# Inverse-transform matmul on plain fp32 operands, with removal of its hi/lo split and a re-interleaving of the Scalar, Vector and Tensor engine steps

A Trainium2 kernel in raw Bass, reviewed for correctness before it was run.

## The reference

~~~python
import numpy as np
import jax
import jax.numpy as jnp
def _softmax(x, axis=-1):
    return jax.nn.softmax(x, axis=axis)
def _gelu(x):
    return jax.nn.gelu(x, approximate=True)
def _silu(x):
    return jax.nn.silu(x)
def _sigmoid(x):
    return jax.nn.sigmoid(x)
def _layernorm(x, axis=-1, eps=1e-05):
    m = jnp.mean(x, axis=axis, keepdims=True)
    v = jnp.var(x, axis=axis, keepdims=True)
    return (x - m) / jnp.sqrt(v + eps)
def _scatter_add(tgt, idx, src, axis=0):
    return tgt.at[idx].add(src)
def _segment_sum(src, seg, n):
    return jax.ops.segment_sum(src, seg, n)
kernel_name = 'mk_vit_tower_d1_tok_img768_r4_7ef2d5'
def setup_inputs(seed: int=0):
    np.random.seed(seed)
    _w = jnp.asarray
    def _rec_inputs():
        import jax
        import jax.numpy as jnp
        _rk = jax.random.key(seed)
        x = -0.00016672 + 0.999947 * jax.random.normal(jax.random.fold_in(_rk, 1), (64, 224, 224, 3), jnp.float32)
        return x
    x = _rec_inputs()
    def _L0_tok_setup():
        import jax, jax.numpy as jnp
        import numpy as np
        PATCH = 16
        EMBED = 192
        key = jax.random.key(seed)
        k1, k2 = jax.random.split(key)
        images = jax.random.normal(k1, (64, 96, 96, 3), dtype=jnp.float32)
        patch_dim = PATCH * PATCH * 3
        W = jax.random.normal(k2, (patch_dim, EMBED), dtype=jnp.float32) * patch_dim ** (-0.5)
        b = jnp.zeros((EMBED,), dtype=jnp.float32)
        return {'images': images, 'W': W, 'b': b}
    _L0_tok_all = _L0_tok_setup()
    _L0_tok_in = {k: v for k, v in _L0_tok_all.items() if k in ('W', 'b')}
    del _L0_tok_all
    def _L0_attn_setup():
        import jax, jax.numpy as jnp
        import numpy as np
        DIM = 192
        NUM_HEADS = 12
        HEAD_DIM = DIM // NUM_HEADS
        key = jax.random.key(seed)
        k_x, k_a, k_v, k_p, k_b = jax.random.split(key, 5)
        B, N = (4, 512)
        s = 0.02
        return {'x': jax.random.normal(k_x, (B, N, DIM), dtype=jnp.float32), 'W_A': jax.random.normal(k_a, (DIM, NUM_HEADS), dtype=jnp.float32) * s, 'W_V': jax.random.normal(k_v, (DIM, DIM), dtype=jnp.float32) * s, 'W_proj': jax.random.normal(k_p, (DIM, DIM), dtype=jnp.float32) * s, 'b_proj': jax.random.normal(k_b, (DIM,), dtype=jnp.float32) * s}
    _L0_attn_all = _L0_attn_setup()
    _L0_attn_in = {k: v for k, v in _L0_attn_all.items() if k in ('W_A', 'W_V', 'W_proj', 'b_proj')}
    del _L0_attn_all
    def _L0_ffn_setup():
        import jax, jax.numpy as jnp
        import numpy as np
        EPS = 1e-06
        def l2_normalize(x, axis):
            norm = jnp.sqrt(jnp.square(x).sum(axis=axis, keepdims=True))
            return x * (1.0 / (norm + EPS))
        key = jax.random.key(seed)
        ks = jax.random.split(key, 8)
        b, m, d = (32, 256, 192)
        n, p = (8, 4)
        h = d // 8
        X = jax.random.normal(ks[0], (b, m, d), dtype=jnp.float32)
        std_slot = float(np.sqrt(2.0 / (d + n * p)))
        slot_params = jax.random.normal(ks[1], (d, n, p), dtype=jnp.float32) * std_slot
        scale = jnp.ones((), dtype=jnp.float32)
        W_down = jax.random.normal(ks[2], (n, d, h), dtype=jnp.float32) * float(np.sqrt(1.0 / d))
        b_down = jnp.zeros((n, h), dtype=jnp.float32)
        W_up = jax.random.normal(ks[3], (n, h, d), dtype=jnp.float32) * float(np.sqrt(1.0 / h))
        b_up = jnp.zeros((n, d), dtype=jnp.float32)
        return {'X': X, 'slot_params': slot_params, 'scale': scale, 'W_down': W_down, 'b_down': b_down, 'W_up': W_up, 'b_up': b_up}
    _L0_ffn_all = _L0_ffn_setup()
    _L0_ffn_in = {k: v for k, v in _L0_ffn_all.items() if k in ('slot_params', 'scale', 'W_down', 'b_down', 'W_up', 'b_up')}
    del _L0_ffn_all
    return {'x': x, 'L0_tok_W': _L0_tok_in['W'], 'L0_tok_b': _L0_tok_in['b'], 'L0_attn_W_A': _L0_attn_in['W_A'], 'L0_attn_W_V': _L0_attn_in['W_V'], 'L0_attn_W_proj': _L0_attn_in['W_proj'], 'L0_attn_b_proj': _L0_attn_in['b_proj'], 'L0_ffn_slot_params': _L0_ffn_in['slot_params'], 'L0_ffn_scale': _L0_ffn_in['scale'], 'L0_ffn_W_down': _L0_ffn_in['W_down'], 'L0_ffn_b_down': _L0_ffn_in['b_down'], 'L0_ffn_W_up': _L0_ffn_in['W_up'], 'L0_ffn_b_up': _L0_ffn_in['b_up']}
def reference(x, L0_tok_W, L0_tok_b, L0_attn_W_A, L0_attn_W_V, L0_attn_W_proj, L0_attn_b_proj, L0_ffn_slot_params, L0_ffn_scale, L0_ffn_W_down, L0_ffn_b_down, L0_ffn_W_up, L0_ffn_b_up):
    import jax
    import jax.numpy as jnp
    def _L0_tok_ref(images, W, b):
        import jax, jax.numpy as jnp
        import numpy as np
        PATCH = 16
        EMBED = 192
        B, H, Wd, C = images.shape
        p = PATCH
        hp, wp = (H // p, Wd // p)
        x = images.reshape(B, hp, p, wp, p, C)
        x = x.transpose(0, 1, 3, 2, 4, 5)
        x = x.reshape(B, hp * wp, p * p * C)
        return jnp.einsum('bnd,de->bne', x, W) + b
    def _L0_attn_ref(x, W_A, W_V, W_proj, b_proj):
        import jax, jax.numpy as jnp
        import numpy as np
        DIM = 192
        NUM_HEADS = 12
        HEAD_DIM = DIM // NUM_HEADS
        B, N, C = x.shape
        h, hd = (NUM_HEADS, HEAD_DIM)
        z = jnp.einsum('bnc,ch->bhn', x, W_A)
        z_star = jax.nn.softmax(z, axis=-1)
        pos = jnp.arange(N)
        idx = (pos[None, :] - pos[:, None]) % N
        roll = z_star[:, :, idx] / N
        V = jnp.einsum('bnc,cd->bnd', x, W_V).reshape(B, N, h, hd).transpose(0, 2, 1, 3)
        out = jnp.einsum('bhij,bhjd->bhid', roll, V)
        out = out.transpose(0, 2, 1, 3).reshape(B, N, C)
        out = jnp.einsum('bnc,cd->bnd', out, W_proj) + b_proj
        return out
    def _L0_ffn_ref(X, slot_params, scale, W_down, b_down, W_up, b_up):
        import jax, jax.numpy as jnp
        import numpy as np
        EPS = 1e-06
        def l2_normalize(x, axis):
            norm = jnp.sqrt(jnp.square(x).sum(axis=axis, keepdims=True))
            return x * (1.0 / (norm + EPS))
        b, m, d = X.shape
        _, n, p = slot_params.shape
        Xn = l2_normalize(X, axis=-1)
        sp = l2_normalize(slot_params, axis=1) * scale
        logits = jnp.einsum('bmd,dnp->bmnp', Xn, sp)
        D = jax.nn.softmax(logits, axis=1)
        C = jax.nn.softmax(logits.reshape(b, m, n * p), axis=2).reshape(b, m, n, p)
        X_tilde = jnp.einsum('bmd,bmnp->bnpd', Xn, D)
        H = jax.nn.gelu(jnp.einsum('bnpd,ndh->bnph', X_tilde, W_down) + b_down[None, :, None, :], approximate=False)
        Y_tilde = jnp.einsum('bnph,nhd->bnpd', H, W_up) + b_up[None, :, None, :]
        Y = jnp.einsum('bnpd,bmnp->bmd', Y_tilde, C)
        return Y
    h = _L0_tok_ref(x, L0_tok_W, L0_tok_b)
    h = h + _L0_attn_ref(_layernorm(h, axis=-1), L0_attn_W_A, L0_attn_W_V, L0_attn_W_proj, L0_attn_b_proj)
    h = h + _L0_ffn_ref(_layernorm(h, axis=-1), L0_ffn_slot_params, L0_ffn_scale, L0_ffn_W_down, L0_ffn_b_down, L0_ffn_W_up, L0_ffn_b_up)
    return h
_drawn_inputs = setup_inputs
def setup_inputs(seed=0):
    import zlib
    import numpy as np
    out = dict(_drawn_inputs(seed))
    spreads = {'L0_tok_b': (0.0, 0.1), 'L0_ffn_b_down': (0.0, 0.421), 'L0_ffn_b_up': (0.0, 0.301)}
    factors = {'L0_attn_W_A': 54.408,
     'L0_attn_W_V': 51.064,
     'L0_attn_W_proj': 51.713,
     'L0_attn_b_proj': 2.949,
     'L0_ffn_slot_params': 8.0,
     'L0_ffn_W_down': 8.0,
     'L0_ffn_W_up': 3.023}
    for name, (base, spread) in spreads.items():
        noise = np.random.default_rng([zlib.crc32(name.encode()), seed]).standard_normal(out[name].shape)
        drawn = base * np.exp(spread * noise) if base else spread * noise
        out[name] = jnp.asarray(drawn.astype(out[name].dtype))
    for name, factor in factors.items():
        out[name] = (out[name] * factor).astype(out[name].dtype)
    return out
~~~

## The kernel before

This version passed the check below.

Parts that the change does not touch are left out, as marked.

~~~python
import numpy as np
from contextlib import ExitStack
import concourse.bass as bass
from concourse import mybir
from concourse.alu_op_type import AluOpType as ALU
F32 = mybir.dt.float32
F32R = mybir.dt.float32r
ACT = mybir.ActivationFunctionType
AX = mybir.AxisListType
IMAGES, SIDE, PATCH, COLORS = 64, 224, 16, 3
GRID = SIDE // PATCH
TOK = GRID * GRID
HALF = TOK // 2
QTR = HALF // 2
DIM = 192
CH = DIM // 2
PIX = PATCH * COLORS
PDIM = PATCH * PIX
KQ = PDIM // 128
HEADS = 12
HD = DIM // HEADS
GI = 8
GROUPS = IMAGES // GI
GROWS = GI * GRID
QI = 4
NE, NP = 8, 4
SLOTS = NE * NP
HID = DIM // 8
J_ACT = 4
J_VEC = GRID - J_ACT
# ... lines 31 to 61 left out
def build(nc, x, tok_W, tok_b, W_A, W_V, W_proj, b_proj, slot_params, scale, W_down, b_down, W_up,
          b_up, t_ident, t_forward, t_inverse, t_heads, t_mask, t_one, out):
    ctx = ExitStack()
    with ctx:
        def sb(name, shape, dtype=F32):
            return ctx.enter_context(nc.sbuf_tensor(name, shape, dtype))
        def sb_parts(name, shape):
            return [sb(name + part, shape, F32R) for part in ("_hi", "_lo")]
        def sem(name):
            return ctx.enter_context(nc.semaphore(name))
        ident = sb("ident", [128, 128])
        fwd = sb("fwd", [HALF, 2, HALF])
        inv = sb("inv", [HALF, 2, TOK])
        headb = sb("headb", [HALF, 2, 3, HALF])
        mask = sb("mask", [128, 2, SLOTS])
        one = sb("one", [128, 1])
        w_tok = sb("w_tok", [128, KQ, DIM])
        b_tok = sb("b_tok", [GROWS, DIM])
        w_a = sb("w_a", [CH, 2, 32])
        w_v = sb("w_v", [CH, 2, DIM])
        w_p = sb("w_p", [CH + 1, 2, DIM])
        w_v_parts = sb_parts("w_v", [CH, 2, DIM])
        w_p_parts = sb_parts("w_p", [CH + 1, 2, DIM])
        inv_parts = sb_parts("inv", [HALF, 2, TOK])
        slots = sb("slots", [CH, 2, SLOTS])
        slots_sq = sb("slots_sq", [CH, 2, SLOTS])
        slot_norm = sb("slot_norm", [CH, 4, 2, NP])
        slots_n = sb("slots_n", [CH, 2, SLOTS])
        scale_c = sb("scale_c", [CH, 1])
        halves = sb("halves", [128, 2, 2, QI])
        neg_halves = sb("neg_halves", [128, 2, QI])
        w_dn = sb("w_dn", [CH, 2, NE, 32])
        w_up = sb("w_up", [128, 2, DIM])
        b_dn = sb("b_dn", [128, 2])
        x_raw = [sb(f"x_raw{i}", [GROWS, PATCH, GRID // 2 * PIX]) for i in range(2)]
        x_pat = [sb(f"x_pat{i}", [GROWS, PDIM]) for i in range(2)]
# ... lines 98 to 107 left out
        spec = [sb(f"spec{i}", [CH, 2, TOK]) for i in range(QI)]
        spec_parts = [sb_parts(f"spec{i}", [CH, 2, TOK]) for i in range(QI)]
        zh = sb("zh", [128, TOK])
        zh_t = sb("zh_t", [HALF, 2, 128])
        z_e = sb("z_e", [128, TOK])
        z_n = sb("z_n", [128, TOK])
        z_m = sb("z_m", [128, 3])
        z_t = sb("z_t", [HALF, 2, 128])
        coef = sb("coef", [HALF, 4, QI, HEADS])
        v_own = [sb(f"v_own{i}", [HALF, 2, DIM]) for i in range(2)]
        v_cross = [sb(f"v_cross{i}", [HALF, 2, DIM]) for i in range(2)]
        u_spec = [sb(f"u_spec{i}", [HALF, 2, DIM]) for i in range(2)]
        u_parts = [sb_parts(f"u_spec{i}", [HALF, 2, DIM]) for i in range(2)]
        mix_parts = [sb_parts(f"mix_t{i}", [CH + 1, 2, TOK]) for i in range(2)]
        st2 = sb("st2", [HALF, 2, QI, 6])
        sm2 = sb("sm2", [HALF, 8, 2, QI])
        xn = sb("xn", [HALF, QI, 2, DIM])
        xn_t = [sb(f"xn_t{i}", [CH, 2, TOK]) for i in range(2)]
        lg = sb("lg", [128, TOK])
        d_e = sb("d_e", [128, TOK])
        d_m = sb("d_m", [128, 3])
        d_t = sb("d_t", [HALF, 2, 128])
        c_s = sb("c_s", [HALF, 2 * QI, SLOTS])
        c_e = sb("c_e", [HALF, 2 * QI, SLOTS])
        c_n = sb("c_n", [HALF, 2 * QI, SLOTS])
# ... lines 133 to 141 left out
        bank = [ctx.enter_context(nc.psum_tensor(f"bank{i}", [128, 512], F32)) for i in range(8)]
        TR, HB, P, F = bank[0], bank[1], bank[2:6], bank[6:8]
# ... lines 144 to 153 left out
        s_xt = sem("s_xt")
        s_tok = sem("s_tok")
        s_rows = sem("s_rows")
        s_h = [sem(f"s_hq{i}") for i in range(2)]
        s_var = sem("s_var")
        s_rstd = sem("s_rstd")
        s_xln = sem("s_xln")
        s_sd = sem("s_sd")
        s_A = sem("s_A")
        s_spec = sem("s_spec")
        s_spec_lo = sem("s_spec_lo")
        s_parts = sem("s_parts")
        s_u_hi = sem("s_u_hi")
        s_u_lo = sem("s_u_lo")
        s_mix_lo = sem("s_mix_lo")
        s_zp = sem("s_zp")
        s_za = sem("s_za")
        s_zv = sem("s_zv")
        s_B = sem("s_B")
        s_v = sem("s_v")
        s_u = sem("s_u")
        s_E = sem("s_E")
        s_mix = sem("s_mix")
        s_D = sem("s_D")
        s_h1 = sem("s_h1")
        s_var2 = sem("s_var2")
# ... lines 180 to 232 left out
        N_CONST = 16 * (len(consts) + len(padded))
# ... lines 234 to 299 left out
        def _(pool):
            for t in (w_a, w_dn, w_up, b_dn, y_blk):
                nc.gpsimd.memset(t[...], 0.0)
            nc.gpsimd.memset(halves[:, :, :, :], 0.5)
            nc.gpsimd.memset(neg_halves[:, :, :], -0.5).then_inc(s_pool, 1)
            pool.wait_ge(s_pool, 1)
            nc.gpsimd.memset(w_p[CH:CH + 1, 0, :], 0.0)
            nc.gpsimd.memset(mix_parts[0][0][CH:CH + 1, :, :].bitcast(F32), 1.0)
            nc.gpsimd.memset(mix_parts[1][0][CH:CH + 1, :, :].bitcast(F32), 1.0).then_inc(s_zero, 1)
            def halves_sums(g, q):
                quad = 2 * g + q
                pool.wait_ge(s_var, quad + 1)
                nc.gpsimd.tensor_tensor(sm[:, 1, :, :], sm[:, 3, :, :], neg_halves[0:HALF, :, :],
                                        ALU.pow).then_inc(s_rstd, 1)
                for i in range(QI):
                    pool.wait_ge(s_xln, quad * QI + i + 1)
                    if not isinstance(quad, int) or quad > 0:
                        pool.wait_ge(s_A, quad * QI + i - 3)
                    a = xln[i]
                    nc.gpsimd.tensor_tensor(sumdif[i][:, 0, :], a[:, 0, :], a[:, 1, :], ALU.add)
                    nc.gpsimd.tensor_tensor(sumdif[i][:, 1, :], a[:, 0, :], a[:, 1, :],
                                            ALU.subtract).then_inc(s_sd, 1)
            def roots(quad):
                pool.wait_ge(s_var2, quad + 1)
                nc.gpsimd.tensor_tensor(sm2[:, 5:7, :, :], sm2[:, 2:4, :, :], halves[0:HALF, :, :, :],
                                        ALU.pow).then_inc(s_root, 1)
            def spectra_low(quad):
                for i in range(QI):
                    b = quad * QI + i
                    pool.wait_ge(s_spec, b + 1)
                    if not isinstance(quad, int) or quad > 0:
                        pool.wait_ge(s_B, b - 3)
                    hi, lo = spec_parts[i]
                    nc.gpsimd.tensor_tensor(lo[:, :, :], spec[i][:, :, :], hi[:, :, :].bitcast(F32),
                                            ALU.subtract).then_inc(s_spec_lo, 1)
            def spectra_sums(quad):
                for i in range(QI):
                    b = quad * QI + i
                    pool.wait_ge(s_v, b + 1)
                    nc.gpsimd.tensor_tensor(u_spec[i % 2][:, :, :], v_own[i % 2][:, :, :], v_cross[i % 2][:, :, :],
                                            ALU.add).then_inc(s_u, 1)
                    hi, lo = u_parts[i % 2]
                    pool.wait_ge(s_u_hi, b + 1)
                    nc.gpsimd.tensor_tensor(lo[:, :, :], u_spec[i % 2][:, :, :], hi[:, :, :].bitcast(F32),
                                            ALU.subtract).then_inc(s_u_lo, 1)
            def group(g, before, after):
                if before:
                    roots(2 * g - 1)
                spectra_low(2 * g)
                halves_sums(g, 1)
                spectra_sums(2 * g)
                roots(2 * g)
                spectra_low(2 * g + 1)
                spectra_sums(2 * g + 1)
                if after:
                    halves_sums(g + 1, 0)
            halves_sums(0, 0)
            pool.wait_ge(s_zero, 1)
            pool.wait_ge(s_ready, 2)
            nc.gpsimd.tensor_tensor(slot_norm[:, 1], slot_norm[:, 0], halves[0:CH, 0, :, :], ALU.pow).then_inc(s_ready, 1)
            group(0, False, True)
            with pool.Fori(1, GROUPS - 1) as g:
                group(g, True, True)
            group(GROUPS - 1, True, False)
            roots(2 * GROUPS - 1)
        @block.scalar
        def _(act):
            def x_evac(g, j, halves=(0, 1), start=False):
                n = g * GRID + j
                for i in halves:
                    if i == 0 and (j >= 2 or not isinstance(g, int) or g > 0):
                        act.wait_ge(s_tok, n - 1)
                    act.wait_ge(s_tr, 2 * n + i + 1)
                    src = (TR, F[0])[i] if start else TR
                    nc.scalar.copy(x_t[j % 2][:, 3 * i:3 * i + 3, :],
                                   src[:, 0:3 * GROWS].rearrange("p (q m) -> p q m", q=3)).then_inc(s_xt, 1)
            def patches(g, j):
                if isinstance(g, int) and g == 0:
                    act.wait_ge((s_x_first, s_x[0])[j // 2], 16)
                elif j == 0:
                    act.wait_ge(s_x[0], 16 * g + 16)
                nc.scalar.copy(x_pat[j % 2][:, :].rearrange("p (r c) -> p r c", r=PATCH),
                               x_raw[0][:, :, j * PIX:(j + 1) * PIX]).then_inc(s_pat_a, 1)
            def two_halves(bk, parts, n):
                return bk[0:parts, 0:2 * n].rearrange("p (c k) -> p c k", c=2)
            def spectra(quad, i):
                act.wait_ge(s_A, quad * QI + i + 1)
                src = P[i % 2][0:CH, 0:2 * TOK].rearrange("p (s k) -> p s k", s=2)
                nc.scalar.copy(spec[i][:, :, :], src)
                nc.scalar.copy(spec_parts[i][0][:, :, :], src).then_inc(s_spec, 1)
            def head_step(quad, step):
                act.wait_ge(s_zp, quad * 5 + step + 1)
                if step == 0:
                    nc.scalar.copy(zh[:, :], P[0][:, 0:TOK]).then_inc(s_za, 1)
                elif step == 1:
                    nc.scalar.copy(zh_t[:, :, :], two_halves(P[1], HALF, 128)).then_inc(s_za, 1)
                elif step == 2:
                    act.wait_ge(s_zv, quad * 2 + 1)
                    nc.scalar.activation(z_e[:, :], P[0][:, 0:TOK], ACT.Exp, bias=z_m[:, 0:1],
                                         accum_out=z_m[:, 1:2]).then_inc(s_za, 1)
                elif step == 3:
                    nc.scalar.copy(z_t[:, :, :], two_halves(P[1], HALF, 128)).then_inc(s_za, 1)
                else:
                    c = P[0][0:HALF, 0:3 * QI * HEADS].rearrange("p (k b h) -> p k b h", k=3, b=QI)
                    nc.scalar.copy(coef[:, 0:3, :, :], c)
                    nc.scalar.mul(coef[:, 3, :, :], c[:, 2], -1.0).then_inc(s_za, 1)
            def u_high(quad, i):
                b = quad * QI + i
                act.wait_ge(s_u, b + 1)
                if i >= 2 or not isinstance(quad, int) or quad > 0:
                    act.wait_ge(s_E, b - 1)
                nc.scalar.copy(u_parts[i % 2][0][:, :, :], u_spec[i % 2][:, :, :]).then_inc(s_u_hi, 1)
            def mixed(quad, i):
                b = quad * QI + i
                act.wait_ge(s_E, b + 1)
                if i >= 2 or not isinstance(quad, int) or quad > 0:
                    act.wait_ge(s_D, b - 1)
                nc.scalar.copy(mix_parts[i % 2][0][0:CH, :, :], two_halves(P[2], CH, TOK)).then_inc(s_mix, 1)
            def xn_evac(quad, i):
                act.wait_ge(s_X, quad * QI + i + 1)
                nc.scalar.copy(xn_t[i % 2][:, :, :], two_halves(F[i % 2], CH, TOK)).then_inc(s_xnt, 1)
            def logits_copy(quad):
                act.wait_ge(s_L, quad + 1)
                nc.scalar.copy(lg[:, :], P[3][:, 0:TOK]).then_inc(s_la, 1)
            def dispatch_exp(quad):
                act.wait_ge(s_lmax, quad + 1)
                nc.scalar.activation(d_e[:, :], P[3][:, 0:TOK], ACT.Exp, bias=d_m[:, 0:1],
                                     accum_out=d_m[:, 1:2]).then_inc(s_la, 1)
            def dispatch_evac(quad):
                act.wait_ge(s_DT, quad + 1)
                nc.scalar.copy(d_t[:, :, :], two_halves(F[1], HALF, 128)).then_inc(s_dt, 1)
            def combine_exp(quad):
                act.wait_ge(s_csub, quad + 1)
                nc.scalar.activation(c_e[:, :, :], c_s[:, :, :], ACT.Exp).then_inc(s_cexp, 1)
            def combine_evac(quad):
                act.wait_ge(s_CT, quad + 1)
                nc.scalar.copy(c_t[:, :, :], two_halves(F[0], 128, HALF)).then_inc(s_ct, 1)
            def slots_evac(quad):
                act.wait_ge(s_XST, quad + 1)
                nc.scalar.copy(xs_t[:, :, :, :, :].rearrange("p s b n m -> p s (b n m)"),
                               two_halves(P[3], CH, 128)).then_inc(s_xst, 1)
            def gelu(quad):
                act.wait_ge(s_DN, quad + 1)
                for i in range(2):
                    last = nc.scalar.activation(hid[:, i, :], F[1][:, i * QI * NP:(i + 1) * QI * NP], ACT.Gelu,
                                                bias=b_dn[:, i:i + 1])
                last.then_inc(s_gelu, 1)
            def y_evac(quad):
                act.wait_ge(s_UP, quad + 1)
                for b in range(QI):
                    at = slice(32 * b, 32 * b + 32)
                    last = nc.scalar.copy(y_blk[at, b, :], F[1][at, 0:DIM])
                last.then_inc(s_yb, 1)
            def step(g, q, tok, att=True, ffn=True, early=0):
                quad, behind = 2 * g + q, 2 * g + q - 1
                def done(slot):
                    return slot < early
                def embed(slot, halves=(0, 1), early=False):
                    j = (0, 9)[q] + slot
                    if done(slot) and not early:
                        return
                    if tok and j < GRID:
                        x_evac(g + 1, j, halves)
                        if j + 2 < J_ACT and 1 in halves:
                            patches(g + 1, j + 2)
                def at(f, *a):
                    if att:
                        f(quad, *a)
                def ex(f, *a):
                    if ffn:
                        f(behind, *a)
                if q == 0 and tok:
                    patches(g + 1, 0)
                if early:
                    patches(g + 1, 1)
                for slot in range(early):
                    embed(slot, early=True)
                if q == 1:
                    embed(0)
                at(spectra, 0)
                at(spectra, 1)
                if q == 0:
                    embed(0, (0,))
                at(spectra, 2)
                if q == 0 and tok and not early:
                    patches(g + 1, 1)
                at(spectra, 3)
                if q == 0:
                    embed(0, (1,))
                embed(1)
                at(head_step, 0)
                ex(xn_evac, 0)
                ex(xn_evac, 1)
                embed(2, (0,))
                ex(xn_evac, 2)
                embed(2, (1,))
                ex(xn_evac, 3)
                at(head_step, 1)
                ex(logits_copy)
                embed(3)
                ex(dispatch_exp)
                at(head_step, 2)
                embed(4)
                ex(combine_exp)
                ex(dispatch_evac)
                at(head_step, 3)
                embed(5)
                at(head_step, 4)
                ex(combine_evac)
                ex(slots_evac)
                ex(gelu)
                embed(6)
                at(u_high, 0)
                at(u_high, 1)
                at(mixed, 0)
                ex(y_evac)
                at(u_high, 2)
                at(mixed, 1)
                if q == 0:
                    embed(7)
                at(u_high, 3)
                at(mixed, 2)
                if q == 0:
                    embed(8)
                at(mixed, 3)
            for j in range(2):
                patches(0, j)
            for j in range(GRID):
                x_evac(0, j, start=True)
                if j + 2 < J_ACT:
                    patches(0, j + 2)
            act.wait_ge(s_const, N_CONST)
            step(0, 0, True, ffn=False, early=4)
            step(0, 1, True)
            with act.Fori(1, GROUPS - 1) as g:
                step(g, 0, True)
                step(g, 1, True)
# ... lines 537 to 540 left out
        def _(dve):
            LINKS = {"norm": (s_vn, 3), "heads": (s_vh, 1), "experts": (s_vf, 11)}
            linked = {}
            def link(ins, quad, part):
                own, each = LINKS[part]
                linked[part] = linked.get(part, 0) % each + 1
                ins.then_inc(own, 1)
                dve.wait_ge(own, quad * each + linked[part])
            def patches(g, j):
                n = g * GRID + j
                s, w = j // 7, j % 7
# ... lines 552 to 556 left out
            def rows(g, j, start=False):
# ... lines 558 to 563 left out
                nc.vector.tensor_tensor(dst[:, j, :], src[0:GROWS, 0:DIM], b_tok[:, :],
                                        ALU.add).then_inc(s_rows, 1)
            def moments(stats, m, quad, part):
                me, mo = stats[:, :, :, 1], stats[:, :, :, 4]
                nc.vector.tensor_tensor(m[:, 0, :, :], me, mo, ALU.add)
# ... lines 569 to 574 left out
            def norm_stats(g, q):
# ... lines 576 to 582 left out
                nc.vector.scalar_tensor_tensor(sm[:, 3, :, :], sm[:, 2, :, :], LN_EPS, sm[:, 4, :, :],
                                               ALU.add, ALU.add).then_inc(s_var, 1)
            def norm(g, q, i):
                quad = 2 * g + q
                if i == 0:
# ... lines 588 to 601 left out
            def products(quad, i):
                b = quad * QI + i
                dve.wait_ge(s_B, b + 1)
                if i >= 2 or not isinstance(quad, int) or quad > 0:
                    dve.wait_ge(s_u, b - 1)
                v = P[i % 2][0:HALF, 0:2 * DIM].rearrange("p (s h d) -> p s h d", s=2, d=HD)
                for dst, c0 in ((v_own, 0), (v_cross, 2)):
# ... lines 609 to 611 left out
                last.then_inc(s_v, 1)
            def mixed_low(quad, i):
                dve.wait_ge(s_mix, quad * QI + i + 1)
                hi, lo = mix_parts[i % 2]
                nc.vector.tensor_tensor(lo[0:CH, :, :], P[2][0:CH, 0:2 * TOK].rearrange("p (c k) -> p c k", c=2),
                                        hi[0:CH, :, :].bitcast(F32), ALU.subtract).then_inc(s_mix_lo, 1)
            def residual(quad, i, q):
                b = quad * QI + i
                dve.wait_ge(s_D, b + 1)
# ... lines 621 to 651 left out
            def combine_sub(quad):
                dve.wait_ge(s_LT, quad + 1)
                l_t = F[0][0:HALF, 0:256].rearrange("p (k s) -> p k s", s=SLOTS)
                link(nc.vector.tensor_reduce(c_m[:, 0, :], l_t, AX.X, ALU.max), quad, "experts")
                nc.vector.tensor_tensor(c_s[:, :, :], l_t, spread(c_m[:, 0, :]), ALU.subtract).then_inc(s_csub, 1)
            def combine_norm(quad):
                dve.wait_ge(s_cexp, quad + 1)
# ... lines 659 to 671 left out
            def output(quad, u, q):
                c, pair = u // 2, u % 2
                if u == 0 and (not isinstance(quad, int) or quad >= 2):
                    dve.wait_ge(s_out[q], 16 * (quad + 1 - q))
                dve.wait_ge(s_Y, quad * 4 + u + 1)
                b0 = q * QI + 2 * pair
                nc.vector.tensor_tensor(o_sb[q][:, c, 2 * pair:2 * pair + 2, :],
                                        F[u % 2][0:HALF, 0:2 * DIM].rearrange("p (b d) -> p b d", b=2),
                                        h1[:, c, b0:b0 + 2, :], ALU.add).then_inc(s_o, 1)
            def split_weights():
                dve.wait_ge(s_const, N_CONST)
                dve.wait_ge(s_zero, 1)
                whole = ((w_v, w_v_parts), (w_p, w_p_parts), (inv, inv_parts))
                for w, (hi, _) in whole:
                    nc.vector.tensor_copy(hi[...], w[...]).then_inc(s_parts, 1)
                dve.wait_ge(s_parts, 3)
                for w, (hi, lo) in whole:
                    nc.vector.tensor_tensor(lo[...], w[...], hi[...].bitcast(F32), ALU.subtract).then_inc(s_parts, 1)
            def scale_slots():
                dve.wait_ge(s_const, N_CONST)
                nc.vector.tensor_tensor(slots_sq[:, :, :], slots[:, :, :], slots[:, :, :], ALU.mult).then_inc(s_ready, 1)
                dve.wait_ge(s_ready, 1)
                nc.vector.tensor_reduce(slot_norm[:, 0], slots_sq[:, :, :].rearrange("p s (n m) -> p s m n", m=NP),
                                        AX.X, ALU.add).then_inc(s_ready, 1)
                dve.wait_ge(s_ready, 3)
                nc.vector.tensor_scalar(slot_norm[:, 2], slot_norm[:, 1], L2_EPS, None, ALU.add).then_inc(s_ready, 1)
                dve.wait_ge(s_ready, 4)
                nc.vector.reciprocal(slot_norm[:, 3], slot_norm[:, 2]).then_inc(s_ready, 1)
# ... lines 700 to 708 left out
            def step(g, q, tok, att=True, ffn=True, early=0):
                quad, behind = 2 * g + q, 2 * g + q - 1
                def done(slot):
                    return slot < early
                def embed(slot, early=False):
                    j = (0, 9)[q] + slot
                    if done(slot) and not early:
                        return
                    if tok and J_ACT <= j + 2 < GRID:
                        patches(g + 1, j + 2)
                    if tok and 1 <= j <= GRID:
# ... lines 720 to 723 left out
                def ex(f, *a):
                    if ffn:
                        f(behind, *a)
                def ahead(f, *a):
                    if q == 0 and att:
                        f(g, 1, *a)
                    elif tok:
                        f(g + 1, 0, *a)
                if early:
# ... lines 733 to 736 left out
                    for i in range(QI):
                        norm(0, 0, i)
                    for slot in range(3, early):
                        embed(slot, early=True)
                if early:
                    scale_slots()
                    split_weights()
# ... lines 744 to 749 left out
                if q == 0:
                    ahead(norm_stats)
                ex(slot_max)
                embed(3)
# ... lines 754 to 756 left out
                ex(combine_sub)
                embed(4)
                ex(combine_norm)
                ex(slot_inputs)
                embed(5)
                if q == 0:
                    for i in range(QI):
                        ahead(norm, i)
                at(products, 0)
                at(products, 1)
                ex(hidden_blocks)
                embed(6)
                if q == 1:
                    ahead(norm_stats)
                at(products, 2)
                at(mixed_low, 0)
                at(residual, 0, q)
                if q == 0:
                    embed(7)
                at(products, 3)
                ex(output, 0, 1 - q)
                at(mixed_low, 1)
                at(residual, 1, q)
                ex(output, 1, 1 - q)
                if q == 0:
                    embed(8)
                if q == 1:
                    ahead(norm, 0)
                    ahead(norm, 1)
                ex(output, 2, 1 - q)
                if q == 1:
                    ahead(norm, 2)
                    ahead(norm, 3)
                at(mixed_low, 2)
                at(residual, 2, q)
                ex(output, 3, 1 - q)
                at(mixed_low, 3)
                at(residual, 3, q)
            dve.wait_ge(s_embed, 48)
            for j in range(GRID):
                if J_ACT <= j + 2 < GRID:
                    patches(0, j + 2)
                rows(0, j, start=True)
            step(0, 0, True, ffn=False, early=4)
            step(0, 1, True)
            with dve.Fori(1, GROUPS - 1) as g:
                step(g, 0, True)
                step(g, 1, True)
            step(GROUPS - 1, 0, False)
# ... lines 806 to 808 left out
        def _(pe):
            def mm(dst, lhsT, rhs, start=True, stop=True, **kw):
                return nc.tensor.matmul(dst, lhsT, rhs, start=start, stop=stop, **kw)
            def mm_parts(dst, lhs, rhs, start=True, stop=True):
                mm(dst, lhs[0], rhs[0], start=start, stop=False)
                mm(dst, lhs[0], rhs[1], start=False, stop=False)
                return mm(dst, lhs[1], rhs[0], start=False, stop=stop)
            def turn_x(g, j, i, start=False):
                n = g * GRID + j
                if i == 0 and j < J_ACT:
                    pe.wait_ge(s_pat_a, g * J_ACT + j + 1)
                elif i == 0:
                    pe.wait_ge(s_pat_v, g * J_VEC + j - J_ACT + 1)
                if start and j >= 1:
                    pe.wait_ge(s_xt, 2 * n - 1 + i)
                elif not start:
# ... lines 825 to 852 left out
            def head_step(quad, k):
                if k == 0:
                    pe.wait_ge(s_spec, quad * QI + QI)
                    for i in range(QI):
                        for s in range(2):
                            last = mm(P[0][32 * i:32 * i + 32, 0:TOK], w_a[:, s, :], spec[i][:, s, :],
                                      start=(s == 0), stop=(s == 1))
                elif k == 1:
# ... lines 861 to 864 left out
                elif k == 2:
                    pe.wait_ge(s_za, quad * 5 + 2)
                    for c in range(2):
                        last = mm(P[0][:, 0:TOK], zh_t[:, c, :], inv[:, c, :], start=(c == 0), stop=(c == 1))
                elif k == 3:
                    pe.wait_ge(s_zv, quad * 2 + 2)
                    for c in range(2):
                        last = nc.tensor.transpose(P[1][0:HALF, c * 128:(c + 1) * 128],
                                                   z_n[:, c * HALF:(c + 1) * HALF], ident[:, :])
                else:
                    pe.wait_ge(s_za, quad * 5 + 4)
                    for k in range(3):
                        dst = P[0][0:HALF, k * QI * HEADS:(k + 1) * QI * HEADS].rearrange("p (b h) -> p b h", b=QI)
                        for c in range(2):
                            rows_c = z_t[:, c, :].rearrange("p (b h) -> p b h", b=QI)[:, :, 0:HEADS]
                            last = mm(dst, headb[:, c, k, :], rows_c, start=(c == 0), stop=(c == 1))
                last.then_inc(s_zp, 1)
            def values(quad, i):
                if i == 0:
                    pe.wait_ge(s_za, quad * 5 + 5)
                    pe.wait_ge(s_parts, 6)
                elif i >= 2:
                    pe.wait_ge(s_v, quad * QI + i - 1)
                pe.wait_ge(s_spec_lo, quad * QI + i + 1)
                for c in range(2):
                    for s in range(2):
                        last = mm_parts(P[i % 2][0:HALF, c * DIM:(c + 1) * DIM],
                                        [part[:, s, c * HALF:(c + 1) * HALF] for part in spec_parts[i]],
                                        [part[:, s, :] for part in w_v_parts], start=(s == 0), stop=(s == 1))
                last.then_inc(s_B, 1)
            def inverse(quad, i):
                b = quad * QI + i
                pe.wait_ge(s_u_lo, b + 1)
                if i >= 1 or not isinstance(quad, int) or quad > 0:
                    pe.wait_ge(s_mix_lo, b)
                for s in range(2):
                    for c in range(2):
                        last = mm_parts(P[2][0:CH, s * TOK:(s + 1) * TOK],
                                        [part[:, c, s * CH:(s + 1) * CH] for part in u_parts[i % 2]],
                                        [part[:, c, :] for part in inv_parts], start=(c == 0), stop=(c == 1))
                last.then_inc(s_E, 1)
            def project(quad, i):
                b = quad * QI + i
                pe.wait_ge(s_mix_lo, b + 1)
                if i >= 1 or not isinstance(quad, int) or quad > 0:
                    pe.wait_ge(s_h1, b)
                for c in range(2):
                    tk = slice(c * HALF, (c + 1) * HALF)
                    dst, (hi, lo), (w_hi, w_lo) = P[3][0:HALF, c * DIM:(c + 1) * DIM], mix_parts[i % 2], w_p_parts
                    mm_parts(dst, (hi[0:CH, 0, tk], lo[0:CH, 0, tk]), (w_hi[0:CH, 0, :], w_lo[0:CH, 0, :]), stop=False)
                    mm(dst, hi[:, 1, tk], w_hi[:, 1, :], start=False, stop=False)
                    mm(dst, hi[:, 1, tk], w_lo[:, 1, :], start=False, stop=False)
                    last = mm(dst, lo[0:CH, 1, tk], w_hi[0:CH, 1, :], start=False)
                last.then_inc(s_D, 1)
            def turn_units(quad, i):
                pe.wait_ge(s_xn, quad * QI + i + 1)
                if i >= 2:
                    pe.wait_ge(s_xnt, quad * QI + i - 1)
                elif not isinstance(quad, int) or quad > 0:
                    pe.wait_ge(s_o, quad * 4)
                for s in range(2):
# ... lines 926 to 930 left out
            def logits(quad, i):
                pe.wait_ge(s_xnt, quad * QI + i + 1)
                for s in range(2):
                    last = mm(P[3][32 * i:32 * i + 32, 0:TOK], slots_n[:, s, :], xn_t[i % 2][:, s, :],
                              start=(s == 0), stop=(s == 1))
                if i == QI - 1:
# ... lines 937 to 984 left out
            def combine(quad, u):
# ... lines 986 to 989 left out
                if u >= 2:
                    pe.wait_ge(s_o, quad * 4 + u - 1)
                mm(F[u % 2][0:HALF, 0:2 * DIM], c_t[:, c, :],
                   y_blk[:, 2 * pair:2 * pair + 2, :].rearrange("p b d -> p (b d)")).then_inc(s_Y, 1)
            def step(g, q, tok, att=True, ffn=True, early=0):
                quad, behind = 2 * g + q, 2 * g + q - 1
                def done(slot):
                    return slot < early
                def embed(slot, halves=(0, 1), early=False):
                    j = (0, 9)[q] + slot
                    for i in halves if early or not done(slot) else ():
                        if tok and j < GRID:
                            turn_x(g + 1, j, i)
                        if tok and 1 <= j <= GRID:
                            embed_x(g + 1, j - 1, i)
                def at(f, *a):
                    if att:
                        f(quad, *a)
                def ex(f, *a):
                    if ffn:
                        f(behind, *a)
                for slot in range(early):
                    embed(slot, early=True)
                if early:
                    pe.wait_ge(s_const, N_CONST)
                    pe.wait_ge(s_zero, 1)
                if q == 1:
                    embed(0)
                at(forward, 0)
                at(forward, 1)
                if q == 0:
                    embed(0, (0,))
                at(forward, 2)
                at(forward, 3)
                if q == 0:
                    embed(0, (1,))
                embed(1)
                at(head_step, 0)
                ex(turn_units, 0)
                ex(turn_units, 1)
                embed(2, (0,))
                ex(logits, 0)
                ex(turn_units, 2)
                ex(logits, 1)
                embed(2, (1,))
                ex(turn_units, 3)
                ex(logits, 2)
                at(head_step, 1)
# ... lines 1038 to 1101 left out
_INS = ["x", "L0_tok_W", "L0_tok_b", "L0_attn_W_A", "L0_attn_W_V", "L0_attn_W_proj", "L0_attn_b_proj",
        "L0_ffn_slot_params", "L0_ffn_scale", "L0_ffn_W_down", "L0_ffn_b_down", "L0_ffn_W_up", "L0_ffn_b_up"]
def kernel(**inputs):
# ... lines 1105 to 1115 left out
    for name, a in arrays.items():
        args.append(nc.dram_tensor(name, a.shape, mybir.dt.from_np(a.dtype), kind="ExternalInput").ap())
    args.append(nc.dram_tensor("out", (IMAGES, TOK, DIM), F32, kind="ExternalOutput").ap())
# ... lines 1119 to 1122 left out
~~~

## The change

The inverse spectral transform ran as three float32r matmuls on hi/lo splits of `u_spec` and `inv`. It now runs as one fp32 matmul per block directly on `u_spec` and `inv`, which removes the split buffers, the `u_high` copies, the GpSimd low-part subtraction and two semaphores. The critical chain from products through sum, inverse and mix becomes shorter. `mixed_low` is issued earlier on the Vector engine, and the first embedding slot is spread between the forward transforms in both half-steps, to keep the engines busy.

~~~diff
--- before.py
+++ after.py
@@ -81,9 +81,8 @@
         w_v = sb("w_v", [CH, 2, DIM])
         w_p = sb("w_p", [CH + 1, 2, DIM])
         w_v_parts = sb_parts("w_v", [CH, 2, DIM])
         w_p_parts = sb_parts("w_p", [CH + 1, 2, DIM])
-        inv_parts = sb_parts("inv", [HALF, 2, TOK])
         slots = sb("slots", [CH, 2, SLOTS])
         slots_sq = sb("slots_sq", [CH, 2, SLOTS])
         slot_norm = sb("slot_norm", [CH, 4, 2, NP])
         slots_n = sb("slots_n", [CH, 2, SLOTS])
@@ -116,9 +115,8 @@
         coef = sb("coef", [HALF, 4, QI, HEADS])
         v_own = [sb(f"v_own{i}", [HALF, 2, DIM]) for i in range(2)]
         v_cross = [sb(f"v_cross{i}", [HALF, 2, DIM]) for i in range(2)]
         u_spec = [sb(f"u_spec{i}", [HALF, 2, DIM]) for i in range(2)]
-        u_parts = [sb_parts(f"u_spec{i}", [HALF, 2, DIM]) for i in range(2)]
         mix_parts = [sb_parts(f"mix_t{i}", [CH + 1, 2, TOK]) for i in range(2)]
         st2 = sb("st2", [HALF, 2, QI, 6])
         sm2 = sb("sm2", [HALF, 8, 2, QI])
         xn = sb("xn", [HALF, QI, 2, DIM])
@@ -162,10 +160,8 @@
         s_A = sem("s_A")
         s_spec = sem("s_spec")
         s_spec_lo = sem("s_spec_lo")
         s_parts = sem("s_parts")
-        s_u_hi = sem("s_u_hi")
-        s_u_lo = sem("s_u_lo")
         s_mix_lo = sem("s_mix_lo")
         s_zp = sem("s_zp")
         s_za = sem("s_za")
         s_zv = sem("s_zv")
@@ -335,14 +331,12 @@
             def spectra_sums(quad):
                 for i in range(QI):
                     b = quad * QI + i
                     pool.wait_ge(s_v, b + 1)
+                    if i >= 2 or not isinstance(quad, int) or quad > 0:
+                        pool.wait_ge(s_E, b - 1)
                     nc.gpsimd.tensor_tensor(u_spec[i % 2][:, :, :], v_own[i % 2][:, :, :], v_cross[i % 2][:, :, :],
                                             ALU.add).then_inc(s_u, 1)
-                    hi, lo = u_parts[i % 2]
-                    pool.wait_ge(s_u_hi, b + 1)
-                    nc.gpsimd.tensor_tensor(lo[:, :, :], u_spec[i % 2][:, :, :], hi[:, :, :].bitcast(F32),
-                                            ALU.subtract).then_inc(s_u_lo, 1)
             def group(g, before, after):
                 if before:
                     roots(2 * g - 1)
                 spectra_low(2 * g)
@@ -402,14 +396,8 @@
                 else:
                     c = P[0][0:HALF, 0:3 * QI * HEADS].rearrange("p (k b h) -> p k b h", k=3, b=QI)
                     nc.scalar.copy(coef[:, 0:3, :, :], c)
                     nc.scalar.mul(coef[:, 3, :, :], c[:, 2], -1.0).then_inc(s_za, 1)
-            def u_high(quad, i):
-                b = quad * QI + i
-                act.wait_ge(s_u, b + 1)
-                if i >= 2 or not isinstance(quad, int) or quad > 0:
-                    act.wait_ge(s_E, b - 1)
-                nc.scalar.copy(u_parts[i % 2][0][:, :, :], u_spec[i % 2][:, :, :]).then_inc(s_u_hi, 1)
             def mixed(quad, i):
                 b = quad * QI + i
                 act.wait_ge(s_E, b + 1)
                 if i >= 2 or not isinstance(quad, int) or quad > 0:
@@ -469,24 +457,17 @@
                     if ffn:
                         f(behind, *a)
                 if q == 0 and tok:
                     patches(g + 1, 0)
-                if early:
                     patches(g + 1, 1)
                 for slot in range(early):
                     embed(slot, early=True)
-                if q == 1:
-                    embed(0)
                 at(spectra, 0)
                 at(spectra, 1)
-                if q == 0:
-                    embed(0, (0,))
+                embed(0, (0,))
                 at(spectra, 2)
-                if q == 0 and tok and not early:
-                    patches(g + 1, 1)
+                embed(0, (1,))
                 at(spectra, 3)
-                if q == 0:
-                    embed(0, (1,))
                 embed(1)
                 at(head_step, 0)
                 ex(xn_evac, 0)
                 ex(xn_evac, 1)
@@ -508,17 +489,13 @@
                 ex(combine_evac)
                 ex(slots_evac)
                 ex(gelu)
                 embed(6)
-                at(u_high, 0)
-                at(u_high, 1)
                 at(mixed, 0)
                 ex(y_evac)
-                at(u_high, 2)
                 at(mixed, 1)
                 if q == 0:
                     embed(7)
-                at(u_high, 3)
                 at(mixed, 2)
                 if q == 0:
                     embed(8)
                 at(mixed, 3)
@@ -680,12 +657,12 @@
                                         h1[:, c, b0:b0 + 2, :], ALU.add).then_inc(s_o, 1)
             def split_weights():
                 dve.wait_ge(s_const, N_CONST)
                 dve.wait_ge(s_zero, 1)
-                whole = ((w_v, w_v_parts), (w_p, w_p_parts), (inv, inv_parts))
+                whole = ((w_v, w_v_parts), (w_p, w_p_parts))
                 for w, (hi, _) in whole:
                     nc.vector.tensor_copy(hi[...], w[...]).then_inc(s_parts, 1)
-                dve.wait_ge(s_parts, 3)
+                dve.wait_ge(s_parts, 2)
                 for w, (hi, lo) in whole:
                     nc.vector.tensor_tensor(lo[...], w[...], hi[...].bitcast(F32), ALU.subtract).then_inc(s_parts, 1)
             def scale_slots():
                 dve.wait_ge(s_const, N_CONST)
@@ -765,33 +742,34 @@
                 at(products, 0)
                 at(products, 1)
                 ex(hidden_blocks)
                 embed(6)
+                at(mixed_low, 0)
                 if q == 1:
                     ahead(norm_stats)
                 at(products, 2)
-                at(mixed_low, 0)
+                at(mixed_low, 1)
                 at(residual, 0, q)
                 if q == 0:
                     embed(7)
                 at(products, 3)
                 ex(output, 0, 1 - q)
-                at(mixed_low, 1)
+                at(mixed_low, 2)
                 at(residual, 1, q)
                 ex(output, 1, 1 - q)
                 if q == 0:
                     embed(8)
                 if q == 1:
                     ahead(norm, 0)
                     ahead(norm, 1)
+                at(mixed_low, 3)
+                at(residual, 2, q)
+                if q == 1:
+                    ahead(norm, 2)
                 ex(output, 2, 1 - q)
                 if q == 1:
-                    ahead(norm, 2)
                     ahead(norm, 3)
-                at(mixed_low, 2)
-                at(residual, 2, q)
                 ex(output, 3, 1 - q)
-                at(mixed_low, 3)
                 at(residual, 3, q)
             dve.wait_ge(s_embed, 48)
             for j in range(GRID):
                 if J_ACT <= j + 2 < GRID:
@@ -881,9 +859,9 @@
                 last.then_inc(s_zp, 1)
             def values(quad, i):
                 if i == 0:
                     pe.wait_ge(s_za, quad * 5 + 5)
-                    pe.wait_ge(s_parts, 6)
+                    pe.wait_ge(s_parts, 4)
                 elif i >= 2:
                     pe.wait_ge(s_v, quad * QI + i - 1)
                 pe.wait_ge(s_spec_lo, quad * QI + i + 1)
                 for c in range(2):
@@ -893,16 +871,15 @@
                                         [part[:, s, :] for part in w_v_parts], start=(s == 0), stop=(s == 1))
                 last.then_inc(s_B, 1)
             def inverse(quad, i):
                 b = quad * QI + i
-                pe.wait_ge(s_u_lo, b + 1)
+                pe.wait_ge(s_u, b + 1)
                 if i >= 1 or not isinstance(quad, int) or quad > 0:
                     pe.wait_ge(s_mix_lo, b)
                 for s in range(2):
                     for c in range(2):
-                        last = mm_parts(P[2][0:CH, s * TOK:(s + 1) * TOK],
-                                        [part[:, c, s * CH:(s + 1) * CH] for part in u_parts[i % 2]],
-                                        [part[:, c, :] for part in inv_parts], start=(c == 0), stop=(c == 1))
+                        last = mm(P[2][0:CH, s * TOK:(s + 1) * TOK], u_spec[i % 2][:, c, s * CH:(s + 1) * CH],
+                                  inv[:, c, :], start=(c == 0), stop=(c == 1))
                 last.then_inc(s_E, 1)
             def project(quad, i):
                 b = quad * QI + i
                 pe.wait_ge(s_mix_lo, b + 1)
@@ -1012,18 +989,14 @@
                     embed(slot, early=True)
                 if early:
                     pe.wait_ge(s_const, N_CONST)
                     pe.wait_ge(s_zero, 1)
-                if q == 1:
-                    embed(0)
                 at(forward, 0)
                 at(forward, 1)
-                if q == 0:
-                    embed(0, (0,))
+                embed(0, (0,))
                 at(forward, 2)
+                embed(0, (1,))
                 at(forward, 3)
-                if q == 0:
-                    embed(0, (1,))
                 embed(1)
                 at(head_step, 0)
                 ex(turn_units, 0)
                 ex(turn_units, 1)
~~~

## The check

The check is the build for the chip, then a run in the instruction-level simulator with its race detector on. The run must end, and the outputs must be finite and agree with the reference within bounds. The ways it can end:

A. it passes
B. a data race: two accesses to the same memory (SBUF, PSUM or DRAM) that nothing orders, a PSUM bank conflict among them
C. a semaphore race: a wait that different increments can meet, or an increment or clear that is not ordered with a wait and can change what the wait sees
D. deadlock or hang: instructions wait on each other for ever, whether the build finds the cycle, the simulator stops, or the run times out
E. NaN or inf turns up in an output or on the way
F. wrong values: finite, but they differ from the reference by more than the check allows
G. a read of memory that was never written or still holds another tile's data, or an access out of bounds
H. the build refuses the kernel: no space, an operand or instruction that the hardware rules do not allow, or a check of the builder such as low-precision accumulation
I. the chip stops the program with an error

## The review, before the run

**`u_spec` reuse.** GpSimd writes it and now PE reads it directly. Write to read is ordered by `pe.wait_ge(s_u, b + 1)`. Read to rewrite is ordered by the new `pool.wait_ge(s_E, b - 1)`, which means inverses 0..b-2 are complete, and b-2 is the last user of buffer `i % 2`. In quad 0, i=2 and i=3 wait for 1 and 2. In quad 1, i=0 waits for 3. The two skipped waits are the first uses of each buffer. Safe.

**Orderings that passed through the removed semaphores.** `s_u` is raised after `pool.wait_ge(s_v, b + 1)`. PE therefore still inherits that the products have finished reading P[0], P[1] and `coef`. ACT inherits it through `s_E` in `mixed`. `v_own` and `v_cross` are still guarded by `dve.wait_ge(s_u, b - 1)`.

**P[2] and `mix_parts`.** Inverse b waits for `s_mix_lo` >= b. `mixed` waits for `s_E` and `s_D`, and `mixed_low` waits for `s_mix`. ACT and DVE never read the bank together. Each s-half closes its two-matmul group before the next `start=True`. Safe.

**`s_parts`.** Two copies and two subtractions give 4 increments. The waits are 2 inside `split_weights` and 4 in `values`. `inv` itself is covered by the PE's `s_const` wait. Safe.

**Deadlock from the new Vector order.**
- `mixed_low(0)` now precedes `products(2)`. It needs inverse(0), hence sum(0) and products(0). `values(2)` and `values(3)` wait on Vector only for products 0 and 1, already issued.
- `mixed_low(1)` now precedes residual(0), products(3) and output(0). Inverse(1) needs sum(1) and `mixed_low(0)`, both available.
- `mixed_low(2)` follows products(2) and residual(0). Project(1) needs `s_h1` for residual(0), so it cannot block. Sum(2) needs inverse(0), and `mixed(2)` needs project(0).
- `mixed_low(3)` follows products(3) and residual(1), which project(2) needs. Sum(3) needs inverse(1), and `mixed(3)` needs project(1).
- In q=1, `norm(0)` waits for `s_rstd`, which GpSimd raises after all four sums. Sum(3) needs products(3) and inverse(1), both earlier. No cycle.

The tail of the PE step is not shown. A cycle needs combine(2) (waits for output(0)) ahead of inverse(1), or combine(3) (waits for output(1)) ahead of inverse(2). The first is excluded. In the old q=0 order, Vector `embed(7)` preceded output(0). That slot's rows need PE's `embed(7)`, whose second half follows ACT's evacuation after `mixed(1)`, which needs inverse(1). The second is not strictly excluded, but the old order placed output(3) after `mixed_low(2)`, which suggests a late combine(3).

**Embedding slot 0.** PE runs forward 0, 1, half 0, forward 2, half 1, forward 3. ACT runs spectra 0, 1, half 0, spectra 2, half 1, spectra 3. The orders match. Half 1's turn needs ACT's half 0, which precedes spectra(2). In q=1, `x_evac` for j=9 waits for `s_tok` n-1, i.e. embedding 7, done in the previous q=0 `embed(8)`. Vector's rows for j=8 wait for PE work that needs only sums and spectra already in motion.

**Earlier `patches(g + 1, 1)`.** It overwrites `x_pat[1]`, last read by the turn of j=13. ACT's own `x_evac` of j=13 in the preceding step waited for both halves. The `s_x[0]` wait in `patches(g + 1, 0)` precedes it. With `early`, the two patches stay back to back as before.

**Link counters.** No visibly linked operation changes order within its part. `mixed_low` and `output` contain no link.

**Shapes and numerics.** lhsT is 98x96, rhs is 98x196, and the output is 96x196 at column s·196, 392 columns in one bank. Both operands are fp32, as in `head_step` 2 with the same `inv`. Precision is no worse than the three-term split. SBUF use falls.

**Least trusted place.** The new Vector order around `mixed_low(2)` against the unseen PE tail.

A 88%, B 3%, C 1%, D 5%, E 0.5%, F 1%, G 0.5%, H 0.8%, I 0.2%.

Forecast: A.

## The result

The version passed the check.

## Which parts matter

Each of these was run through the same check:

- the change without its part at lines 85 to 167 (from `inv_parts = sb_parts("inv", [HALF, 2, TOK])`) of the kernel before: passed the check

## Why

The run ended with matching outputs and no race report, so the new order of waits closed in simulation. The printed lines show how.

**`u_spec` as a direct matmul operand.** PE reads it after `pe.wait_ge(s_u, b + 1)`. GpSimd overwrites the same buffer two images later, behind `pool.wait_ge(s_E, b - 1)`. `s_E` rises once per inverse, so that wait means inverses 0 to b-2 are done, and b-2 is the last reader of buffer `i % 2`.

The new Vector order gives the same guarantee a second way. `products(2)` now stands behind `mixed_low(0)`, which waits for `s_mix`, which ACT raises only after inverse(0). In the same way `products(3)` stands behind `mixed_low(1)`, and the next quad's products stand behind `mixed_low(3)`. GpSimd waits for `s_v` as well. In the old Vector order `products(2)` stood ahead of `mixed_low(0)` and `products(3)` ahead of `mixed_low(1)`, so for those two images the place of `mixed_low` did not give it; the next quad's products stood behind `mixed_low(3)` there too. A threshold of `b + 1` would hang: GpSimd would wait for inverse b before the sum that inverse b needs (not run).

**The wait that ACT lost.** `u_high` held `act.wait_ge(s_u, b + 1)`. ACT rewrites `coef` in the next quad, and Vector's products of this quad presumably read it (those lines are left out). `mixed` still waits for `s_E`, inverse b waits for `s_u`, and `s_u` follows `s_v`. So after `mixed(3)` all four products are done.

**Counts on `s_parts`.** Two pairs remain: two copies, then two subtractions. The waits are `dve.wait_ge(s_parts, 2)` and `pe.wait_ge(s_parts, 4)`. An old 3 or 6 left in place would wait for ever (not run).

**Accumulation in P[2].** The loops run `for s` outside `for c`, so each half's two matmuls finish before the other half starts. Both halves lie in one bank: 392 fp32 columns, 1568 of 2048 bytes. By the Trainium skill's page "PSUM — Partial Sum Buffer", a starting matmul clears the written-bits of its whole bank in the quadrants it writes. With the loops swapped, the second half's start would make the first half's second matmul overwrite its sum (not run).

**Embedding slot 0.** PE and ACT were moved together: transforms 0 and 1, half 0, transform 2, half 1, transform 3. Suppose PE had kept both halves ahead of `forward(0)` in q=1. Outside the start phase both halves use `TR`, so half 1 presumably waits for ACT's half 0 (that wait is left out). ACT's half 0 would stand behind `spectra(0)`, which needs `forward(0)`, which stands behind half 1 on PE: a hang (not run).

**Vector order.** `mixed_low(2)` now stands ahead of `output(1)`. PE's `combine(3)` needs `output(1)`. Had PE issued `combine(3)` before inverse(2), PE would wait for Vector while Vector waits, through ACT, for inverse(2). That PE order is not printed; the run that ended shows no such cycle.

The run with lines 85 to 167 left as before also passed. Removing the declarations of the unused buffers and semaphores is therefore not what makes the version pass. No run separates the remaining parts. Neither result shows how large the numerical error is, nor whether the kernel became faster.

## On a chip

The pass does not show that an fp32 matmul on silicon gives the same error as the simulator, nor whether one fp32 matmul is faster than three float32r ones; nothing shown settles either. The hand-offs in P[2] between PE, ACT and Vector rest on the semaphores in the code; the Trainium skill's PSUM page says that two engines in the same bank and quadrant at once raise an error and mostly corrupt data, so these waits matter there too.

## The review in hindsight

The forecast was right. The step that decided it was the walk through the new Vector order, asking for each moved `mixed_low` which products, residuals and projections had already been issued. The counting of `s_E` against `b - 1` and of `s_parts` was also correct.

It was right that `pool.wait_ge(s_E, b - 1)` orders read against rewrite; it did not mention that the new place of `mixed_low(0)` before `products(2)` orders the same pair again.

Two conclusions were thinner than the rest. "Precision is no worse than the three-term split" rested on the same `inv` being used in `head_step`, not on any stated accuracy of either matmul form. The order of `combine(3)` against inverse(2) was left as "suggests a late combine(3)", which is an inference from the old order; the review said so itself and named it the least trusted place. The run closed it.

## What to carry to other kernels

When an intermediate copy and its semaphores are removed, list every ordering that passed through them, including those of engines that only waited there, and find the line that still carries each. When a buffer gains a new direct reader, give its writer a wait on that reader and count the threshold by the buffer's period. When steps move on one in-order engine, check each moved wait against what now stands behind it, and move the matching steps on the other engines together. When two accumulation groups share a PSUM bank and quadrant and each begins with its own `start=True`, keep one closed before the other starts.
